# Cross-attention block followed by a top-1 routed mixture-of-experts feed-forward layer

A Trainium2 kernel in raw Bass, and a series of changes to it. Each change is traced through the code, then its result is given.

The kernel walks over groups of `QB = 4` batches in a software pipeline: sync loads `x` and `ctxT`, PE projects and attends, ACT exponentiates and copies out of PSUM, DVE normalises and adds residuals, and Pool turns the row statistics into layer-norm terms and computes page slots. Each token row, with its token number, expert and layer-norm terms, is scattered by Pool into a DRAM buffer `pages` in which every page belongs to one expert. In a second loop sync loads pages into the ring `pr` of `RING = 20` slots, DVE copies the page's expert weights into the ring `w1p` and normalises the rows, PE and ACT run the two feed-forward matmuls, and Pool scatters the finished rows to `out`. Semaphores alone order the engines: each stage waits for a cumulative count, mostly through `after`, and the page ring is handed back and forth with `page_in{g}` and `wrote{g}`. Several page-loop buffers reuse SBUF that the attention loop has finished with.

## The inputs

The reference program's inputs, by name, type and shape:

~~~text
x: float32 [128, 128, 256]
ctx_1024: float32 [128, 128, 256]
L0_xattn_Wq: float32 [256, 256]
L0_xattn_bq: float32 [256]
L0_xattn_Wk: float32 [256, 256]
L0_xattn_bk: float32 [256]
L0_xattn_Wv: float32 [256, 256]
L0_xattn_bv: float32 [256]
L0_xattn_Wo: float32 [256, 256]
L0_xattn_bo: float32 [256]
L0_ffn_router_w: float32 [32, 256]
L0_ffn_router_b: float32 [32]
L0_ffn_weights1: float32 [32, 256, 64]
L0_ffn_bias1: float32 [32, 64]
L0_ffn_weights2: float32 [32, 64, 256]
L0_ffn_bias2: float32 [32, 256]
~~~

## The kernel

This version passes the check below. Parts that the changes do not touch are left out, as marked.

~~~python
from contextlib import ExitStack
import numpy as np
import concourse.bass as bass
from concourse import mybir
F32 = mybir.dt.float32
F32R = mybir.dt.float32r
BF16 = mybir.dt.bfloat16
I32 = mybir.dt.int32
U32 = mybir.dt.uint32
ALU = mybir.AluOpType
ACT = mybir.ActivationFunctionType
AX = mybir.AxisListType
P = 128
HD = 16
QB = 4
ROW = 260
COL_TOKEN, COL_EXPERT, COL_MEAN, COL_RSTD = 256, 257, 258, 259
NOWHERE = 1 << 30
EPS = 1e-5
RING = 20
GP = 4
W1R = 10
W1C = 192
LAG = 6
DEEP = 4
AT_ONCE = 8
FIRST_PAGES = 40
SCALE = HD ** -0.5
HI_LO = ((0, 0), (0, 1), (1, 0))
ROUND = 1.5 * 2.0 ** 30
C_IDENT, C_TRI, C_MASK, C_SEL, C_DOWN, C_TOKEN, C_ONE = 0, 128, 256, 258, 262, 294, 298
C_ALL = 299
# ... lines 33 to 43 left out
def build(nc, x, ctxT, wq, wk, wv, wo, bq, bk, bv, bo, wr, rb, w1, w2, consts, out):
    NB = x.shape[0]
    D = x.shape[2]
    NQ = NB // QB
    E = wr.shape[2]
    HID = w2.shape[0] - 1
    TOKENS = NB * P
    PAGES = -(-(TOKENS // P + E) // RING) * RING
    x_q = x.rearrange("(q b) t d -> q t b d", b=QB)
    out_rows = out.rearrange("b t d -> (b t) d")
    pages = nc.dram_tensor("pages", (PAGES * P, ROW), F32).ap()
    page_view = pages.rearrange("(n p) c -> p n c", p=P)
    ctx = ExitStack()
    with ctx:
        def sb(name, shape, dt=F32):
            return ctx.enter_context(nc.sbuf_tensor(name, [P] + shape, dt))
        def ps(name):
            return ctx.enter_context(nc.psum_tensor(name, [P, 512], F32))
        def sem(name):
            return ctx.enter_context(nc.semaphore(name))
# ... lines 64 to 103 left out
        t1 = sb("t1", [QB, E])
        slot, slot_i = sb("slot", [QB]), sb("slot_i", [QB], U32)
        tok, expert = sb("tok", [QB]), sb("expert", [QB])
        empty = sb("empty", [ROW])
        w2s = sb("w2s", [E, D])
        w1s = qk[:, 0:E * (2 * HID + 1)].rearrange("p (e h) -> p e h", e=E)
        pr = arena[:, 0:RING * ROW].rearrange("p (n c) -> p n c", c=ROW)
        at_pn = RING * ROW
        pn = arena[:, at_pn:at_pn + DEEP * D].rearrange("p (n c) -> p n c", c=D)
        at_pT = at_pn + DEEP * D
        pnT = arena[:, at_pT:at_pT + DEEP * 2 * P].rearrange("p (n t) -> p n t", n=DEEP)
        at_hT = at_pT + DEEP * 2 * P
        hT = arena[:, at_hT:at_hT + DEEP * P].rearrange("p (n t) -> p n t", n=DEEP)
        at_tab = at_hT + DEEP * P
        table = arena[0:1, at_tab:at_tab + PAGES].bitcast(I32)
        w1p = xs[:, :, :, :].rearrange("p q u d -> p (q u d)")[:, 0:W1R * W1C].rearrange("p (n c) -> p n c", c=W1C)
        own_expert = "the program writes 0 or an expert's number, 0 to E - 1, into every row of every page"
        sc = [ps(f"sc{g}") for g in range(4)]
        mb = [ps("m0"), ps("m1")]
        pA, pB = ps("pA"), ps("pB")
        m1h = mb[1][:, :].bitcast(BF16)
        names = """ld_c0 ld_c1 ld_cst ld_wk ld_wq ld_wv ld_b ld_wo ld_wr ld_w1 ld_w2 fill fill0 fill1 fill2 fill3
          pool_init dve_init cst_ready mask_ready wk_hi wq_hi wv_hi wk_lo wq_lo wv_lo w2_zero ex_init
          bvT_done bvT_out bo_done bo_out rbT_done rbp_out rb4_out
          S_done T_done PV_done O_done V_done proj_done mxT_done xnT_done xn2T_done lg_done lgT_done rk_done
          exp_out V_out proj_out xnT_out xn2T_out lgs_out rk_out xn_out xn2_out
          max_out mxT_out tr_out inv_out nrm_out aT_out x2_out sq_out stat1_out agg1_out xnTl_out
          lg_out top_out eq_out pick_out idx_out hot_out scan_out slot_out
          var1_out pow1_out mr1_out rstd1_out mean2_out sq2_out eps2_out var2_out pow2_out rstd2_out
          ctx_hi ctx_out xb_out tok_out expert_out meta_out
          need_out big_out fresh_out ends_out over_out fits_out old_out
          noff_out step_out fresh_slots all_slots grew_out shift_out nxt_old room_out nxt_out own_slots slot_int
          scattered table_in page_in0 page_in1 page_in2 page_in3 page_in4 wrote0 wrote1 wrote2 wrote3 wrote4
          w1_out pn_out pT_done h_done y_done pT_out h_out po_out""".split()
        names += [f"ld_x{k}_{u}" for k in range(4) for u in range(QB)]
        S = {n: sem(n) for n in names}
        def after(eng, name, per, q, k):
            eng.wait_ge(S[name], q * per + k + 1)
        block = ctx.enter_context(nc.Block())
        def live(q):
            return 0 <= q < NQ
        def back(s, u, n):
            d, v = divmod(u - n, QB)
            return s + d, v
        def proj_bank(q, n):
            return (pA, pB, mb[0], mb[1])[n] if q == 0 else pA
        def xnT_bank(q, h):
            return sc[2 + h] if q == 0 else pA
        def chunk_of(s, u):
            return (s + 2, 0) if u == 3 else (s + 1, u + 1)
        @block.sync
        def _(sp):
            def load_x(q, u):
                sp.dma_start(xs[:, q % 4, u], x[q * QB + u]).then_inc(S[f"ld_x{q % 4}_{u}"], 16)
            def load_ctx(q, c):
                if q >= 1:
                    after(sp, "ctx_out", 1, q - 1, 0)
                sp.dma_start(cT[:, c], ctxT[q, :, c]).then_inc(S[f"ld_c{c}"], 16)
            load_ctx(0, 0)
            load_ctx(0, 1)
            sp.dma_start(wraw[:, 1], wk).then_inc(S["ld_wk"], 16)
            for u in range(QB):
                load_x(0, u)
            sp.dma_start(cst[:, :], consts).then_inc(S["ld_cst"], 16)
            sp.dma_start(wraw[:, 2], wv).then_inc(S["ld_wv"], 16)
            sp.dma_start(wraw[:, 0], wq).then_inc(S["ld_wq"], 16)
            for dst, src in ((bq_s[:, :], bq), (bk_s[:, :], bk), (bv_s[:, :], bv), (bo_s[:, :], bo), (rb_s[:, :], rb)):
                sp.dma_start(dst, src).then_inc(S["ld_b"], 16)
            sp.dma_start(wo_s[:, :, :], wo).then_inc(S["ld_wo"], 16)
            for u in range(QB):
                load_x(1, u)
            sp.dma_start(wr_s[:, :, :], wr).then_inc(S["ld_wr"], 16)
            load_ctx(1, 0)
            load_ctx(1, 1)
# ... lines 178 to 181 left out
            for u in range(QB):
                load_x(3, u)
            sp.wait_ge(S["pool_init"], 6)
            sp.dma_start(page_view[:, 0:FIRST_PAGES, :],
                         empty[:, :].unsqueeze(1).to_broadcast([P, FIRST_PAGES, ROW])).then_inc(S["fill"], 16)
            load_ctx(3, 0)
            load_ctx(3, 1)
            for q in range(NQ):
                for u in range(QB):
                    after(sp, "x2_out", 4, q, u)
                    if live(q + 4):
                        load_x(q + 4, u)
                    n = FIRST_PAGES + 4 * q + u
                    if n < PAGES:
                        sp.dma_start(page_view[:, n, :], empty[:, :]).then_inc(S[f"fill{q % 4}"], 16)
                    if u == 3 and live(q + 4):
                        load_ctx(q + 4, 0)
                    if u == 0 and q >= 1 and live(q + 3):
                        load_ctx(q + 3, 1)
                if q == 1:
                    sp.dma_start(w2s[64:P, :, :], empty[64:P, 0:D].unsqueeze(1).to_broadcast([64, E, D])).then_inc(S["w2_zero"], 16)
                if q == 5:
                    sp.wait_ge(S["w2_zero"], 16)
                    sp.dma_start(w2s[0:HID + 1, :, :], w2).then_inc(S["ld_w2"], 16)
            after(sp, "T_done", 16, NQ - 1, 15)
            sp.dma_start(w1s, w1).then_inc(S["ld_w1"], 16)
            sp.wait_ge(S["scattered"], 64 * NQ)
            with nc.allow_non_contiguous_dma(reason="one word of each page"):
                sp.dma_start(table, pages.rearrange("(n p) c -> n p c", p=P)[:, 0, COL_EXPERT:COL_EXPERT + 1]
                             .rearrange("n c -> c n").bitcast(I32)).then_inc(S["table_in"], 16)
            for n in range(0, PAGES, GP):
                g = n % RING // GP
                if n >= RING:
                    sp.wait_ge(S[f"wrote{g}"], n // RING * (16 * GP))
                sp.dma_start(pr[:, g * GP:(g + 1) * GP, :], page_view[:, n:n + GP, :]).then_inc(S[f"page_in{g}"], 16)
            for g in range(RING // GP):
                sp.wait_ge(S[f"wrote{g}"], 16 * GP * (PAGES // RING))
        @block.gpsimd
        def _(pool):
            pool.memset(half[:, :], -0.5).then_inc(S["pool_init"], 1)
            pool.memset(mx[:, :], 0.0).then_inc(S["pool_init"], 1)
# ... lines 223 to 231 left out
            last_slot, last_token = pool.to_reg(PAGES * P - 1), pool.to_reg(TOKENS - 1)
            def rstd1(q):
                r, m, g = rs1[:, q % 2, :], nm1[:, q % 2, :], ag1[:, q % 2]
                after(pool, "agg1_out", 4, q, 3)
                if q >= 2:
                    after(pool, "xn_out", 2, q - 2, 1)
                pool.tensor_scalar(r, g[:, :, 1], EPS, None, ALU.add).then_inc(S["var1_out"], 1)
                after(pool, "var1_out", 1, q, 0)
                pool.tensor_tensor(r, r, half[:, :], ALU.pow).then_inc(S["pow1_out"], 1)
                after(pool, "pow1_out", 1, q, 0)
                pool.tensor_tensor(m, g[:, :, 0], r, ALU.mult).then_inc(S["mr1_out"], 1)
                after(pool, "mr1_out", 1, q, 0)
                pool.tensor_scalar(m, m, -1.0, None, ALU.mult).then_inc(S["rstd1_out"], 1)
            def rstd2(q, h):
                r, m = row[:, q % 4, 2 * h:2 * h + 2, COL_RSTD], row[:, q % 4, 2 * h:2 * h + 2, COL_MEAN]
                after(pool, "sq_out", 4, q, 2 * h + 1)
                pool.tensor_scalar(m, m, -1.0 / D, None, ALU.mult).then_inc(S["mean2_out"], 1)
                pool.tensor_scalar(r, r, EPS, None, ALU.add).then_inc(S["eps2_out"], 1)
                after(pool, "mean2_out", 2, q, h)
                pool.tensor_tensor(sq2[:, :], m, m, ALU.mult).then_inc(S["sq2_out"], 1)
                after(pool, "sq2_out", 2, q, h)
                after(pool, "eps2_out", 2, q, h)
                pool.tensor_tensor(r, r, sq2[:, :], ALU.subtract).then_inc(S["var2_out"], 1)
                after(pool, "var2_out", 2, q, h)
                pool.tensor_tensor(r, r, half[:, 0:2], ALU.pow).then_inc(S["pow2_out"], 1)
                after(pool, "pow2_out", 2, q, h)
                pool.tensor_tensor(m, m, r, ALU.mult).then_inc(S["rstd2_out"], 1)
            def add_bo(q):
                if q == 0:
                    pool.wait_ge(S["bo_out"], 1)
                after(pool, "xn_out", 2, q, 1)
                pool.tensor_tensor(xs[:, q % 4], xs[:, q % 4], bo_s[:, :].unsqueeze(1).to_broadcast([P, QB, D]),
                                   ALU.add).then_inc(S["xb_out"], 1)
            def split(q):
                for c in range(2):
                    pool.wait_ge(S[f"ld_c{c}"], q * 16 + 16)
                if q >= 2:
                    after(pool, "V_done", 4, q - 2, 3)
                pool.tensor_copy(cHi[:, q % 2], cT[:, :, :]).then_inc(S["ctx_hi"], 1)
                after(pool, "ctx_hi", 1, q, 0)
                pool.tensor_tensor(cLo[:, q % 2], cT[:, :, :], cHi[:, q % 2].bitcast(F32), ALU.subtract).then_inc(S["ctx_out"], 1)
            def meta(q):
                if q == 0:
                    pool.wait_ge(S["ld_cst"], 16)
                    pool.tensor_copy(tok[:, :], cst[:, C_TOKEN:C_TOKEN + QB]).then_inc(S["tok_out"], 1)
                after(pool, "idx_out", 1, q, 0)
                pool.tensor_scalar(expert[:, :], idx[:, :], -1.0, float(E), ALU.mult, ALU.add).then_inc(S["expert_out"], 1)
                after(pool, "tok_out", 1, q, 0)
                pool.tensor_copy(row[:, q % 4, :, COL_TOKEN].bitcast(I32), tok[:, :])
                after(pool, "expert_out", 1, q, 0)
                pool.tensor_copy(row[:, q % 4, :, COL_EXPERT].bitcast(I32), expert[:, :]).then_inc(S["meta_out"], 1)
                pool.tensor_scalar(tok[:, :], tok[:, :], float(QB * P), None, ALU.add).then_inc(S["tok_out"], 1)
            def each(t):
                return t[:, :].unsqueeze(1).to_broadcast([P, QB, E])
            def fresh_pages(q):
                after(pool, "rk_out", 1, q, 0)
                pool.tensor_tensor(need[:, :], total, room[:, :], ALU.subtract).then_inc(S["need_out"], 1)
                after(pool, "need_out", 1, q, 0)
                pool.tensor_scalar(fresh[:, :], need[:, :], (P - 1.0) / 2, ROUND, ALU.add, ALU.add).then_inc(S["big_out"], 1)
                after(pool, "big_out", 1, q, 0)
                pool.tensor_scalar(fresh[:, :], fresh[:, :], ROUND, None, ALU.subtract).then_inc(S["fresh_out"], 1)
                pool.tensor_tensor(fits[:, :, :], rank, each(room), ALU.subtract).then_inc(S["over_out"], 1)
                after(pool, "fresh_out", 1, q, 0)
                pool.tensor_tensor(ends[:, :], fresh[:, :], room[:, :], ALU.add).then_inc(S["ends_out"], 1)
                after(pool, "over_out", 1, q, 0)
                pool.tensor_scalar(fits[:, :, :], fits[:, :, :], 0.0, None, ALU.is_ge).then_inc(S["fits_out"], 1)
                pool.tensor_tensor(slots_old[:, :, :], rank, each(nxt), ALU.add).then_inc(S["old_out"], 1)
# ... lines 299 to 314 left out
                pool.tensor_tensor(shift_d[:, :], grew[:, :], step_d[:, :], ALU.mult).then_inc(S["shift_out"], 1)
                after(pool, "all_slots", 1, q, 0)
                pool.tensor_tensor(t1[:, :, :], t1[:, :, :], hot[:, :, :], ALU.mult).then_inc(S["own_slots"], 1)
                after(pool, "shift_out", 1, q, 0)
                after(pool, "nxt_old", 1, q, 0)
                pool.tensor_tensor(nxt[:, :], nxt[:, :], shift_d[:, :], ALU.add).then_inc(S["nxt_out"], 1)
            def slots_as_integers(q):
                if q >= 1:
                    pool.wait_ge(S["scattered"], q * 64)
                after(pool, "slot_out", 1, q, 0)
                pool.tensor_copy(slot_i[:, :], slot[:, :]).then_inc(S["slot_int"], 1)
            def scatter(q):
                if q == 0:
                    pool.wait_ge(S["fill"], 16)
                if FIRST_PAGES + 4 * q < PAGES:
                    pool.wait_ge(S[f"fill{q % 4}"], q // 4 * 64 + 64)
                after(pool, "slot_int", 1, q, 0)
                after(pool, "meta_out", 1, q, 0)
                for u in range(QB):
                    pool.indirect_dma_start(
                        pages, bass.IndirectOffsetOnAxis(slot_i[:, u:u + 1], 0), row[:, q % 4, u, :], None,
                        bounds_check=last_slot, oob_is_err=False).then_inc(S["scattered"], 16)
            split(0)
            rstd1(0)
            split(1)
            for s in range(-1, NQ + 3):
                if live(s - 1):
                    rstd2(s - 1, 0)
                if live(s - 3):
                    place(s - 3)
                if live(s + 2):
                    rstd1(s + 2)
                if s >= 0 and live(s + 2):
                    split(s + 2)
                if live(s - 3):
                    slots_as_integers(s - 3)
                if live(s + 1):
                    add_bo(s + 1)
                if live(s - 3):
                    if live(s - 1):
                        after(pool, "sq_out", 4, s - 1, 3)
                    scatter(s - 3)
                if live(s - 1):
                    rstd2(s - 1, 1)
                if live(s - 2):
                    meta(s - 2)
                    fresh_pages(s - 2)
            for n in range(PAGES):
                r = n % RING
                after(pool, "po_out", 1, n, 0)
                pool.indirect_dma_start(
                    out_rows, bass.IndirectOffsetOnAxis(pr[:, r, COL_TOKEN:COL_TOKEN + 1].bitcast(U32), 0),
                    pr[:, r, 0:D], None, bounds_check=last_token, oob_is_err=False).then_inc(S[f"wrote{r // GP}"], 16)
        @block.scalar
        def _(act):
            act.wait_ge(S["ld_wk"], 16)
            act.activation(wqkv[:, 1, 0], wraw[:, 1], ACT.Copy).then_inc(S["wk_hi"], 1)
            act.wait_ge(S["ld_wv"], 16)
            act.activation(wqkv[:, 2, 0], wraw[:, 2], ACT.Copy).then_inc(S["wv_hi"], 1)
            act.wait_ge(S["ld_wq"], 16)
            act.activation(wqkv[:, 0, 0], wraw[:, 0], ACT.Copy, scale=SCALE).then_inc(S["wq_hi"], 1)
            def norm1(q, u):
                after(act, "rstd1_out", 1, q, 0)
                ins = act.activation(xn[:, u, :], xs[:, q % 4, u, :], ACT.Identity,
                                     scale=rs1[:, q % 2, u:u + 1], bias=nm1[:, q % 2, u:u + 1])
                if u % 2:
                    ins.then_inc(S["xn_out"], 1)
            def norm2(q, u):
                after(act, "rstd2_out", 2, q, u // 2)
                if u == 0:
                    after(act, "sq_out", 4, q, 2)
                ins = act.activation(xn2[:, u, :], row[:, q % 4, u, 0:D], ACT.Identity,
                                     scale=row[:, q % 4, u, COL_RSTD:COL_RSTD + 1],
                                     bias=row[:, q % 4, u, COL_MEAN:COL_MEAN + 1])
                if u % 2:
                    ins.then_inc(S["xn2_out"], 1)
            def squares(q, u):
                after(act, "x2_out", 4, q, u)
                act.activation(xn2[:, 2 * (u // 3), :], row[:, q % 4, u, 0:D], ACT.Square, scale=D ** -0.5,
                               accum_out=row[:, q % 4, u, COL_RSTD:COL_RSTD + 1]).then_inc(S["sq_out"], 1)
            def xnT_copy(q, h):
                after(act, "xnT_done", 2, q, h)
                act.activation(xnT[:, 0, :, 2 * P * h:2 * P * (h + 1)], xnT_bank(q, h)[:, :].rearrange("p (c t) -> p c t", c=2),
                               ACT.Copy).then_inc(S["xnT_out"], 1)
            def xn2T_copy(q, h):
                after(act, "xn2T_done", 2, q, h)
                act.activation(xn2T[:, :, 2 * P * h:2 * P * (h + 1)], pA[:, :].rearrange("p (c t) -> p c t", c=2),
                               ACT.Copy).then_inc(S["xn2T_out"], 1)
            def exps(q, u):
                for g in range(4):
                    after(act, "T_done", 16, q, 4 * u + g)
                    act.activation(pt[:, u % 2, g].rearrange("p i k -> p (i k)"), sc[g][:, :], ACT.Exp).then_inc(S["exp_out"], 1)
            def v_copy(q, u):
                after(act, "V_done", 4, q, u)
                act.activation(vs[:, q % 2, u, :, 0:HD], sc[0][:, 0:D].rearrange("p (h d) -> p h d", d=HD),
                               ACT.Copy).then_inc(S["V_out"], 1)
            def proj_copy(q, n):
                after(act, "proj_done", 4, q, n)
                c = n % 2
                if n < 2:
                    ins = act.activation(kT[:, q % 2, c], proj_bank(q, n)[:, :], ACT.Identity, bias=bk_s[:, c:c + 1])
                else:
                    for m in range(2):
                        ins = act.activation(qM[:, q % 2, m, c], proj_bank(q, n)[:, :], ACT.Identity,
                                             scale=cst[:, C_MASK + m:C_MASK + m + 1], bias=bqm[:, m, c:c + 1])
                ins.then_inc(S["proj_out"], 1)
            def logits_copy(q):
                after(act, "lg_done", 1, q, 0)
                act.activation(lgs[:, :], sc[1][:, 0:P], ACT.Identity, bias=rbp[:, 0:1]).then_inc(S["lgs_out"], 1)
            def logits_across(q):
                after(act, "lgT_done", 1, q, 0)
                if q >= 1:
                    after(act, "eq_out", 1, q - 1, 0)
                act.activation(lg[:, :, :].rearrange("p u e -> p (u e)"), sc[1][:, 0:P], ACT.Copy).then_inc(S["lg_out"], 1)
            def rank_copy(q):
                after(act, "rk_done", 1, q, 0)
                if q >= 1:
                    after(act, "own_slots", 1, q - 1, 0)
                act.activation(rks[:, :], sc[1][:, 0:(QB + 1) * E], ACT.Copy).then_inc(S["rk_out"], 1)
            act.wait_ge(S["ld_b"], 80)
            for s in range(-2, NQ + 2):
                for u in range(QB):
# ... lines 437 to 440 left out
                    q2, u2 = back(s, u, 2)
                    if s == -2 and u == 2:
                        for v in range(QB):
                            norm1(0, v)
                    if u == 0 and s >= 0 and live(s + 1):
                        norm1(s + 1, 2)
                    if u == 1 and live(s - 1):
                        norm2(s - 1, 1)
                    if u == 3 and s >= -1 and live(s + 2):
                        norm1(s + 2, 0)
                    if live(q2):
                        squares(q2, u2)
                    if live(s):
                        exps(s, u)
                    if u == 2 and live(s - 1):
                        norm2(s - 1, 2)
                    if live(s + 1):
                        v_copy(s + 1, u)
                    if u == 3 and live(s - 1):
                        if s == 1:
                            act.wait_ge(S["rbp_out"], 1)
                        logits_copy(s - 1)
                    if u == 0 and live(s - 2):
# ... lines 464 to 468 left out
                    if u == 2 and live(s - 1):
                        norm2(s - 1, 3)
                    if u == 3 and s >= -1 and live(s + 2):
                        norm1(s + 2, 1)
# ... lines 473 to 479 left out
            def pnT_copy(n):
                after(act, "pT_done", 1, n, 0)
                act.activation(pnT[:, n % DEEP, :], sc[n % 2][:, 0:256], ACT.Copy).then_inc(S["pT_out"], 1)
            def h_copy(n):
                after(act, "h_done", 1, n, 0)
                act.activation(hT[0:HID, n % DEEP, :], sc[2 + n % 2][0:HID, 0:P], ACT.Relu,
                               bias=w1p[0:HID, n % W1R, 2 * HID:2 * HID + 1]).then_inc(S["h_out"], 1)
            for n in range(PAGES + 2):
                if n < PAGES:
# ... lines 489 to 492 left out
        def _(dve):
# ... lines 494 to 497 left out
            def own(name, value, ins):
                ins.then_inc(S[name], 1)
                dve.wait_ge(S[name], value)
            def stats1(q, batches):
                if batches[0] == 0 and q >= 2:
                    after(dve, "rstd1_out", 1, q - 2, 0)
                if q >= 1:
                    after(dve, "agg1_out", 4, q - 1, batches[-1])
                for u in batches:
                    dve.wait_ge(S[f"ld_x{q % 4}_{u}"], q // 4 * 16 + 16)
                    dve.bn_stats(st1[:, u, :], xs[:, q % 4, u, :]).then_inc(S["stat1_out"], 1)
                for u in batches:
                    after(dve, "stat1_out", 4, q, u)
                    dve.bn_aggr(ag1[:, q % 2, u, :], st1[:, u, :]).then_inc(S["agg1_out"], 1)
            def maxima(q, u, half_):
                after(dve, "S_done", 8, q, 2 * u + half_)
                for i in range(2):
                    g = 2 * half_ + i
                    ins = dve.tensor_reduce(mx[:, 32 * g:32 * g + 4], mb[i][:, :].rearrange("p (h k) -> p h k", h=4), AX.X, ALU.max)
                ins.then_inc(S["max_out"], 1)
            def residual(q, u):
# ... lines 519 to 523 left out
                dve.scalar_tensor_tensor(row[:, q % 4, u, 0:D], pB[:, 0:D], 1.0, xs[:, q % 4, u, :], ALU.mult, ALU.add,
                                         accum_out=row[:, q % 4, u, COL_MEAN:COL_MEAN + 1]).then_inc(S["x2_out"], 1)
            def mxT_copy(q, u):
                after(dve, "mxT_done", 4, q, u)
                dve.tensor_copy(mxT[:, :], m1h[:, 0:P]).then_inc(S["mxT_out"], 1)
            def xnT_lo(q, h):
                after(dve, "xnT_out", 2, q, h)
                hi, lo = (xnT[:, n, :, 2 * P * h:2 * P * (h + 1)] for n in range(2))
                dve.tensor_tensor(lo, xnT_bank(q, h)[:, :].rearrange("p (c t) -> p c t", c=2), hi.bitcast(F32),
                                  ALU.subtract).then_inc(S["xnTl_out"], 1)
            def normalise(q, u):
                after(dve, "PV_done", 4, q, u)
                dve.transpose(tr[:, :], pB[:, :]).then_inc(S["tr_out"], 1)
                after(dve, "tr_out", 4, q, u)
                dve.reciprocal(inv[:, :], tr[:, :].rearrange("p (k r) -> p k r", r=32)[:, :, HD]).then_inc(S["inv_out"], 1)
                after(dve, "inv_out", 4, q, u)
                dve.tensor_tensor(nrm[:, :].rearrange("p (k m d) -> p m k d", m=2, d=HD),
                                  tr[:, :].rearrange("p (m k r) -> p m k r", m=2, r=32)[:, :, :, 0:HD],
                                  inv[:, :].rearrange("p (m k) -> p m k", m=2).unsqueeze(3).to_broadcast([P, 2, 8, HD]),
                                  ALU.mult).then_inc(S["nrm_out"], 1)
                after(dve, "nrm_out", 4, q, u)
                dve.transpose(aT[:, :, :].rearrange("p c t -> p (c t)"), nrm[:, :]).then_inc(S["aT_out"], 1)
            def over_e(t):
                return t[:, :].unsqueeze(2).to_broadcast([P, QB, E])
            def best(q):
                after(dve, "lg_out", 1, q, 0)
                own("top_out", q + 1, dve.tensor_reduce(top[:, :], lg[:, :, :], AX.X, ALU.max))
                dve.tensor_tensor(eq[:, :, :], lg[:, :, :], over_e(top), ALU.is_equal).then_inc(S["eq_out"], 1)
            def choose(q):
                down = cst[:, C_DOWN:C_DOWN + E].unsqueeze(1).to_broadcast([P, QB, E])
                after(dve, "eq_out", 1, q, 0)
                own("pick_out", q + 1, dve.tensor_tensor(eq[:, :, :], eq[:, :, :], down, ALU.mult))
                if q >= 1:
                    after(dve, "expert_out", 1, q - 1, 0)
                own("idx_out", q + 1, dve.tensor_reduce(idx[:, :], eq[:, :, :], AX.X, ALU.max))
                if q >= 1:
                    after(dve, "own_slots", 1, q - 1, 0)
                dve.tensor_tensor(hot[:, :, :], down, over_e(idx), ALU.is_equal).then_inc(S["hot_out"], 1)
# ... lines 562 to 565 left out
            def slot_sum(q):
                after(dve, "own_slots", 1, q, 0)
                if q >= 1:
                    after(dve, "slot_int", 1, q - 1, 0)
                dve.tensor_reduce(slot[:, :], t1[:, :, :], AX.X, ALU.add).then_inc(S["slot_out"], 1)
            def low(w):
                dve.wait_ge(S[("wq_hi", "wk_hi", "wv_hi")[w]], 1)
                dve.scalar_tensor_tensor(wqkv[:, w, 1], wraw[:, w], SCALE if w == 0 else 1.0, wqkv[:, w, 0].bitcast(F32),
                                         ALU.mult, ALU.subtract).then_inc(S[("wq_lo", "wk_lo", "wv_lo")[w]], 1)
            def query_masks():
                dve.wait_ge(S["ld_b"], 16 * 5)
                for m in range(2):
                    ins = dve.tensor_scalar(bqm[:, m, :], bq_s[:, :], cst[:, C_MASK + m:C_MASK + m + 1], SCALE, ALU.mult, ALU.mult)
                ins.then_inc(S["mask_ready"], 1)
                dve.tensor_copy(rb4[:, :, :], rb_s[:, :].unsqueeze(1).to_broadcast([P, QB, E])).then_inc(S["rb4_out"], 1)
            def biases():
                dve.wait_ge(S["bvT_done"], 1)
                dve.tensor_copy(bvT[:, :, :].rearrange("p c t -> p (c t)"), pB[:, 0:2 * P]).then_inc(S["bvT_out"], 1)
                dve.wait_ge(S["rbT_done"], 1)
                dve.tensor_copy(rbp[:, :], sc[3][:, 0:1]).then_inc(S["rbp_out"], 1)
            def output_bias():
                dve.wait_ge(S["bo_done"], 1)
                dve.tensor_tensor(bo_s[:, :], bo_s[:, :], pB[:, 0:D], ALU.add).then_inc(S["bo_out"], 1)
            stats1(0, (0, 1, 2, 3))
            dve.wait_ge(S["ld_cst"], 16)
            dve.tensor_copy(ident_b[:, :], cst[:, C_IDENT:C_IDENT + P])
            dve.tensor_copy(tri_b[:, :], cst[:, C_TRI:C_TRI + P])
# ... lines 593 to 597 left out
            for s in range(-2, NQ + 3):
                for u in range(QB):
# ... lines 600 to 604 left out
                    if live(q2):
                        residual(q2, u2)
                    if live(s):
                        mxT_copy(s, u)
                    if u < 2 and live(s + 1):
                        xnT_lo(s + 1, u)
                    if u == 2 and live(s - 2):
                        choose(s - 2)
                    if s == 0 and u == 0:
                        output_bias()
                    if live(q1):
                        normalise(q1, u1)
                    if live(qn):
                        maxima(qn, un, 0)
                    if s == -1 and u == 3:
                        biases()
                    if u == 0:
                        if live(s + 3):
                            stats1(s + 3, (0,))
                        if live(s - 3):
                            slot_sum(s - 3)
                    if u == 1 and live(s - 2):
                        best(s - 2)
                    if u == 2 and live(s + 3):
                        stats1(s + 3, (1, 2))
                    if u == 3:
                        if live(s + 3):
                            stats1(s + 3, (3,))
                        if live(s - 2):
                            scan(s - 2)
            def page_norm(n, e):
                r = n % RING
                if n >= W1R:
                    after(dve, "h_out", 1, n - W1R, 0)
                dve.tensor_copy(w1p[:, n % W1R, 0:2 * HID + 1], w1s[:, bass.ds(e, 1), :].rearrange("p e h -> p (e h)")).then_inc(S["w1_out"], 1)
                if r % GP == 0:
                    dve.wait_ge(S[f"page_in{r // GP}"], n // RING * 16 + 16)
                if n >= DEEP:
                    after(dve, "pT_done", 1, n - DEEP, 0)
                dve.tensor_scalar(pn[:, n % DEEP, :], pr[:, r, 0:D], pr[:, r, COL_RSTD:COL_RSTD + 1],
                                  pr[:, r, COL_MEAN:COL_MEAN + 1], ALU.mult, ALU.add).then_inc(S["pn_out"], 1)
            def page_out(n):
                r = n % RING
                after(dve, "y_done", 1, n, 0)
                dve.scalar_tensor_tensor(pr[:, r, 0:D], mid[n % 4][:, 0:D], 0.0, pr[:, r, 0:D], ALU.max, ALU.add).then_inc(S["po_out"], 1)
            mid = [mb[0], mb[1], pA, pB]
            dve.memset(w1p[:, :, 2 * HID + 1:W1C], 0.0)
            dve.tensor_copy(hT[64:P, :, :].rearrange("p n t -> p (n t)"),
                            cst[64:P, C_ONE:C_ONE + 1].to_broadcast([64, DEEP * P])).then_inc(S["ex_init"], 1)
            dve.wait_ge(S["ld_w1"], 16)
            dve.wait_ge(S["table_in"], 16)
            for n in range(PAGES + LAG):
                if n < PAGES:
                    if n % AT_ONCE == 0:
                        _, experts = nc.values_load_multi_w_load_instructions(table[0:1, n:n + AT_ONCE], engines=(mybir.EngineType.DVE,), min_val=0, max_val=E - 1, skip_runtime_bounds_check_because=own_expert)
                    page_norm(n, experts[n % AT_ONCE])
                if n >= LAG:
                    page_out(n - LAG)
        @block.tensor
        def _(pe):
            ident = cst[:, C_IDENT:C_IDENT + P]
            def transposes(q, h, src, name):
                bank = xnT_bank(q, h) if name == "xnT_done" else pA
                for c in range(2):
                    for v in range(2):
# ... lines 670 to 680 left out
            def values(q, u):
                for i in range(2):
                    for a, b in HI_LO:
                        ins = pe.matmul(sc[0][:, 0:D], (cHi, cLo)[a][:, q % 2, i, u * P:(u + 1) * P], wqkv[:, 2, b, i, :],
                                        start=(i == 0 and (a, b) == HI_LO[0]), stop=(i == 1 and (a, b) == HI_LO[-1]))
                ins.then_inc(S["V_done"], 1)
            def scores_for_max(q, u, half_):
                for j in range(4):
# ... lines 689 to 697 left out
            def scores(q, u):
                for c in range(2):
                    for g in range(4):
                        rows = slice(32 * g, 32 * g + 32)
                        dst = sc[g][:, :].rearrange("p (m c t) -> p c m t", m=2, c=2)[:, c]
                        pe.matmul(dst, kT[rows, q % 2, c, u * P:(u + 1) * P], qM[rows, q % 2, :, c, u * P:(u + 1) * P],
                                  start=(c == 0), stop=False, skip_group_check=True)
# ... lines 705 to 735 left out
            def ranks(q):
# ... lines 737 to 744 left out
                ins.then_inc(S["rk_done"], 1)
            def biases():
                pe.wait_ge(S["ld_b"], 80)
                for c in range(2):
                    ins = pe.transpose(pB[:, c * P:(c + 1) * P], bv_s[:, c * P:(c + 1) * P], ident)
                ins.then_inc(S["bvT_done"], 1)
                pe.wait_ge(S["rb4_out"], 1)
                pe.transpose(sc[3][:, 0:P], rb4[:, :, :].rearrange("p u e -> p (u e)"), ident).then_inc(S["rbT_done"], 1)
            def output_bias():
                pe.wait_ge(S["ld_wo"], 16)
                pe.wait_ge(S["bvT_out"], 1)
                for i in range(2):
                    ins = pe.matmul(pB[:, 0:D], bvT[:, i, :], wo_s[:, i, :], start=(i == 0), stop=(i == 1))
                ins.then_inc(S["bo_done"], 1)
# ... lines 759 to 762 left out
            for s in range(-2, NQ + 2):
                for u in range(QB):
# ... lines 765 to 769 left out
                    if live(s):
# ... lines 771 to 774 left out
                        if u == 0 and live(s - 2):
                            after(pe, "lgs_out", 1, s - 2, 0)
                        if u == 1 and live(s - 2):
                            after(pe, "lg_out", 1, s - 2, 0)
                        if u == 3 and live(s - 2):
                            after(pe, "rk_out", 1, s - 2, 0)
                        if s == 0 and u == 0:
                            pe.wait_ge(S["rbp_out"], 1)
                        scores(s, u)
                    if u < 2 and live(s + 1):
                        if live(bq_) and s >= 0:
                            after(pe, "proj_out", 4, bq_, bn)
                        after(pe, "xn_out", 2, s + 1, u)
                        transposes(s + 1, u, xn, "xnT_done")
# ... lines 789 to 793 left out
                    if s == 0 and u == 0:
                        output_bias()
                    if live(s):
                        max_transpose(s, u)
# ... lines 798 to 861 left out
            def page_first(n):
                after(pe, "w1_out", 1, n, 0)
                after(pe, "pT_out", 1, n, 0)
                if n >= 2:
                    after(pe, "h_out", 1, n - 2, 0)
                for i in range(2):
                    ins = pe.matmul(sc[2 + n % 2][:, 0:P], w1p[:, n % W1R, i * HID:i * HID + P],
                                    pnT[:, n % DEEP, i * P:(i + 1) * P], start=(i == 0), stop=(i == 1))
                ins.then_inc(S["h_done"], 1)
            def page_second(n, e):
                if n >= 4:
                    after(pe, "po_out", 1, n - 4, 0)
                after(pe, "h_out", 1, n, 0)
                pe.matmul(mid[n % 4][:, 0:D], hT[:, n % DEEP, :], w2s[:, bass.ds(e, 1), :].rearrange("p e d -> p (e d)"),
                          start=True, stop=True).then_inc(S["y_done"], 1)
            mid = [mb[0], mb[1], pA, pB]
            pe.wait_ge(S["ex_init"], 1)
            pe.wait_ge(S["ld_w2"], 16)
            pe.wait_ge(S["table_in"], 16)
            for n in range(PAGES + 4):
                if n < PAGES:
                    page_transpose(n)
                if 2 <= n < PAGES + 2:
                    page_first(n - 2)
                if n >= 4:
                    if (n - 4) % AT_ONCE == 0:
                        _, experts = nc.values_load_multi_w_load_instructions(table[0:1, n - 4:n - 4 + AT_ONCE], engines=(mybir.EngineType.PE,), min_val=0, max_val=E - 1, skip_runtime_bounds_check_because=own_expert)
                    page_second(n - 4, experts[(n - 4) % AT_ONCE])
def kernel(**inputs):
    import concourse.bacc as bacc
    from concourse.bass_utils import run_bass_kernel_spmd
    a = {k: np.asarray(v) for k, v in inputs.items()}
    x, c = a["x"], a["ctx_1024"]
    nb, t, d = x.shape
    def columns(w):
        return w.T.reshape(d // P, P, -1).transpose(1, 0, 2)
    def per_feature(v):
        return v.reshape(d // P, P).T
    def on_all(v):
        return np.broadcast_to(v, (P,) + v.shape)
    w1, w2 = a["L0_ffn_weights1"], a["L0_ffn_weights2"]
    e, _, hid = w1.shape
    b1 = np.concatenate([a["L0_ffn_bias1"].T, np.zeros((P - hid, e), np.float32)], 0)[:, :, None]
    arrays = {
        "x_in": x,
        "ctxT": c.reshape(nb // QB, QB, t, d // P, P).transpose(0, 4, 3, 1, 2).reshape(nb // QB, P, d // P, QB * t),
        "wq": columns(a["L0_xattn_Wq"]), "wk": columns(a["L0_xattn_Wk"]),
        "wv": columns(a["L0_xattn_Wv"]), "wo": columns(a["L0_xattn_Wo"]),
        "bq": per_feature(a["L0_xattn_bq"]), "bk": per_feature(a["L0_xattn_bk"]),
        "bv": on_all(a["L0_xattn_bv"]), "bo": on_all(a["L0_xattn_bo"]),
        "wr": columns(a["L0_ffn_router_w"]), "rb": on_all(a["L0_ffn_router_b"]),
        "w1": np.concatenate([w1.reshape(e, d // P, P, hid).transpose(2, 0, 1, 3).reshape(P, e, -1), b1], 2),
        "w2": np.concatenate([w2, a["L0_ffn_bias2"][:, None, :]], 1).transpose(1, 0, 2),
        "consts": constants(),
    }
    arrays = {k: np.ascontiguousarray(v) for k, v in arrays.items()}
    nc = bacc.Bacc("TRN2", target_bir_lowering=False, num_devices=1)
    args = [nc.dram_tensor(k, v.shape, mybir.dt.from_np(v.dtype), kind="ExternalInput").ap() for k, v in arrays.items()]
    args.append(nc.dram_tensor("out", x.shape, F32, kind="ExternalOutput").ap())
    build(nc, *args)
    r = run_bass_kernel_spmd(nc, [arrays], core_ids=[0])
    return r.results[0]["out"]
~~~

## The check

Each version is built for the chip and then run in the instruction-level simulator with its race detector on. The run must end, and the outputs must be finite and agree with the reference within bounds. A version can fail by a data race (a PSUM bank conflict among them), a semaphore race, a deadlock, NaN or inf, wrong values, a read of memory that it has not written, or a refusal by the build. The simulator fills memory that was never written with NaN and refuses most reads of bytes that still belong to an earlier tile.

## Change 1, to the kernel above

~~~diff
--- before.py
+++ after.py
@@ -18,7 +18,7 @@
 NOWHERE = 1 << 30
 EPS = 1e-5
 RING = 20
-GP = 4
+GP = 2
 W1R = 10
 W1C = 192
 LAG = 6
@@ -133,9 +133,10 @@
           ctx_hi ctx_out xb_out tok_out expert_out meta_out
           need_out big_out fresh_out ends_out over_out fits_out old_out
           noff_out step_out fresh_slots all_slots grew_out shift_out nxt_old room_out nxt_out own_slots slot_int
-          scattered table_in page_in0 page_in1 page_in2 page_in3 page_in4 wrote0 wrote1 wrote2 wrote3 wrote4
+          scattered table_in
           w1_out pn_out pT_done h_done y_done pT_out h_out po_out""".split()
         names += [f"ld_x{k}_{u}" for k in range(4) for u in range(QB)]
+        names += [f"page_in{g}" for g in range(RING // GP)] + [f"wrote{g}" for g in range(RING // GP)]
         S = {n: sem(n) for n in names}
         def after(eng, name, per, q, k):
             eng.wait_ge(S[name], q * per + k + 1)
@@ -189,6 +190,8 @@
             for q in range(NQ):
                 for u in range(QB):
                     after(sp, "x2_out", 4, q, u)
+                    if u == 3 and q >= 2:
+                        after(sp, "scattered", 64, q - 2, 63)
                     if live(q + 4):
                         load_x(q + 4, u)
                     n = FIRST_PAGES + 4 * q + u
@@ -638,7 +641,7 @@
                     after(dve, "h_out", 1, n - W1R, 0)
                 dve.tensor_copy(w1p[:, n % W1R, 0:2 * HID + 1], w1s[:, bass.ds(e, 1), :].rearrange("p e h -> p (e h)")).then_inc(S["w1_out"], 1)
                 if r % GP == 0:
-                    dve.wait_ge(S[f"page_in{r // GP}"], n // RING * 16 + 16)
+                    dve.wait_ge(S[f"page_in{r // GP}"], (n // RING + 1) * (16 * GP))
                 if n >= DEEP:
                     after(dve, "pT_done", 1, n - DEEP, 0)
                 dve.tensor_scalar(pn[:, n % DEEP, :], pr[:, r, 0:D], pr[:, r, COL_RSTD:COL_RSTD + 1],
~~~

The change sets `GP` to 2, derives the `page_in` and `wrote` names from `RING // GP`, raises DVE's `page_in` threshold, and adds a `scattered` wait to the sync loop. Two things are to be checked: whether the increments one load gives `page_in{g}` reach the value `page_norm` waits for on each ring turn, and whether the `scattered` wait depends only on work that sync's later DMAs do not feed.

`sp.dma_start(pr[:, g * GP:(g + 1) * GP, :], ...)` still moves a whole group in one DMA and adds 16 to `page_in{g}`. Group 0 is loaded at n = 0 and next at n = 20. `page_norm(0)` waits for `(0 + 1) * (16 * 2)` = 32, so it needs the load of n = 20. Sync issues that load only after `wrote0` >= 32. Pool adds to `wrote0` only after `po_out` >= 1, which DVE gives in `page_out(0)`, issued at n = `LAG` = 6, behind `page_norm(0)`. DVE has 16 of 32 and waits for sync, sync waits for Pool, and Pool waits for DVE.

In round q the `scattered` wait asks for 64 * (q - 1), completed by `scatter(q - 2)` in Pool's step q + 1. Held behind it are `load_x(q + 4, 3)`, for `stats1` at DVE's step q + 1, u == 3, and `load_ctx(q + 4, 0)`, for Pool's step q + 2. The `slot_sum(q - 2)` that feeds the scatter runs at u == 0. That place is sound; the circle on `page_in0` stops the page loop at its first page.

Verdict: it deadlocks.

Result: the version deadlocked.

~~~text
DeadlockException: Deadlock detected!
simulate(): machine quiescent with 26 timeline(s) still parked — deadlock:
  core 0 I-11323: parked on SemWait { wait: SyncWait { sync_type: semaphore, id: 235, ant_name: Some("page_in0"), wait_mode: sem_ge_imm, wait_value: Some(32), wait_reg: None }, receive_overhead_ns: 7 }
  core 0 I-25469: parked on DeviceAcquire { device: Engine { engine: PE, component: WAIT_STAGE }, role: OTHER, parts: DeviceParts { mask: 65535, mode: 0 } }
  core 0 I-25469: parked on SemWait { wait: SyncWait { sync_type: semaphore, id: 212, ant_name: Some("pn_out"), wait_mode: sem_ge_imm, wait_value: Some(1), wait_reg: None }, receive_overhead_ns: 29 }
  core 0 I-25470: parked on DeviceAcquire { device: Engine { engine: PE, component: WAIT_STAGE }, role: OTHER, parts: DeviceParts { mask: 65535, mode: 0 } }
[cut]
~~~

## Change 2, to the kernel above

This one passes the check and is taken as given; a later change starts from it.

~~~diff
--- before.py
+++ after.py
@@ -133,9 +133,10 @@
           ctx_hi ctx_out xb_out tok_out expert_out meta_out
           need_out big_out fresh_out ends_out over_out fits_out old_out
           noff_out step_out fresh_slots all_slots grew_out shift_out nxt_old room_out nxt_out own_slots slot_int
-          scattered table_in page_in0 page_in1 page_in2 page_in3 page_in4 wrote0 wrote1 wrote2 wrote3 wrote4
+          scattered table_in
           w1_out pn_out pT_done h_done y_done pT_out h_out po_out""".split()
         names += [f"ld_x{k}_{u}" for k in range(4) for u in range(QB)]
+        names += [f"page_in{g}" for g in range(RING // GP)] + [f"wrote{g}" for g in range(RING // GP)]
         S = {n: sem(n) for n in names}
         def after(eng, name, per, q, k):
             eng.wait_ge(S[name], q * per + k + 1)
@@ -189,6 +190,8 @@
             for q in range(NQ):
                 for u in range(QB):
                     after(sp, "x2_out", 4, q, u)
+                    if u == 3 and q >= 2:
+                        after(sp, "scattered", 64, q - 2, 63)
                     if live(q + 4):
                         load_x(q + 4, u)
                     n = FIRST_PAGES + 4 * q + u
@@ -213,7 +216,8 @@
                 g = n % RING // GP
                 if n >= RING:
                     sp.wait_ge(S[f"wrote{g}"], n // RING * (16 * GP))
-                sp.dma_start(pr[:, g * GP:(g + 1) * GP, :], page_view[:, n:n + GP, :]).then_inc(S[f"page_in{g}"], 16)
+                for k in range(GP):
+                    sp.dma_start(pr[:, g * GP + k, :], page_view[:, n + k, :]).then_inc(S[f"page_in{g}"], 16)
             for g in range(RING // GP):
                 sp.wait_ge(S[f"wrote{g}"], 16 * GP * (PAGES // RING))
         @block.gpsimd
@@ -638,7 +642,7 @@
                     after(dve, "h_out", 1, n - W1R, 0)
                 dve.tensor_copy(w1p[:, n % W1R, 0:2 * HID + 1], w1s[:, bass.ds(e, 1), :].rearrange("p e h -> p (e h)")).then_inc(S["w1_out"], 1)
                 if r % GP == 0:
-                    dve.wait_ge(S[f"page_in{r // GP}"], n // RING * 16 + 16)
+                    dve.wait_ge(S[f"page_in{r // GP}"], (n // RING + 1) * (16 * GP))
                 if n >= DEEP:
                     after(dve, "pT_done", 1, n - DEEP, 0)
                 dve.tensor_scalar(pn[:, n % DEEP, :], pr[:, r, 0:D], pr[:, r, COL_RSTD:COL_RSTD + 1],
~~~

## Change 3, to the kernel above

This one passes the check and is taken as given; some later changes start from it.

~~~diff
--- before.py
+++ after.py
@@ -318,16 +318,15 @@
                 after(pool, "shift_out", 1, q, 0)
                 after(pool, "nxt_old", 1, q, 0)
                 pool.tensor_tensor(nxt[:, :], nxt[:, :], shift_d[:, :], ALU.add).then_inc(S["nxt_out"], 1)
-            def slots_as_integers(q):
-                if q >= 1:
-                    pool.wait_ge(S["scattered"], q * 64)
-                after(pool, "slot_out", 1, q, 0)
-                pool.tensor_copy(slot_i[:, :], slot[:, :]).then_inc(S["slot_int"], 1)
             def scatter(q):
                 if q == 0:
                     pool.wait_ge(S["fill"], 16)
                 if FIRST_PAGES + 4 * q < PAGES:
                     pool.wait_ge(S[f"fill{q % 4}"], q // 4 * 64 + 64)
+                if q >= 1:
+                    pool.wait_ge(S["scattered"], q * 64)
+                after(pool, "slot_out", 1, q, 0)
+                pool.tensor_copy(slot_i[:, :], slot[:, :]).then_inc(S["slot_int"], 1)
                 after(pool, "slot_int", 1, q, 0)
                 after(pool, "meta_out", 1, q, 0)
                 for u in range(QB):
@@ -346,16 +345,12 @@
                     rstd1(s + 2)
                 if s >= 0 and live(s + 2):
                     split(s + 2)
+                if live(s - 1):
+                    rstd2(s - 1, 1)
                 if live(s - 3):
-                    slots_as_integers(s - 3)
+                    scatter(s - 3)
                 if live(s + 1):
                     add_bo(s + 1)
-                if live(s - 3):
-                    if live(s - 1):
-                        after(pool, "sq_out", 4, s - 1, 3)
-                    scatter(s - 3)
-                if live(s - 1):
-                    rstd2(s - 1, 1)
                 if live(s - 2):
                     meta(s - 2)
                     fresh_pages(s - 2)
@@ -444,16 +439,14 @@
                             norm1(0, v)
                     if u == 0 and s >= 0 and live(s + 1):
                         norm1(s + 1, 2)
-                    if u == 1 and live(s - 1):
-                        norm2(s - 1, 1)
+                    if u in (1, 2) and live(s - 1):
+                        norm2(s - 1, u)
                     if u == 3 and s >= -1 and live(s + 2):
                         norm1(s + 2, 0)
                     if live(q2):
                         squares(q2, u2)
                     if live(s):
                         exps(s, u)
-                    if u == 2 and live(s - 1):
-                        norm2(s - 1, 2)
                     if live(s + 1):
                         v_copy(s + 1, u)
                     if u == 3 and live(s - 1):
@@ -608,8 +601,6 @@
                         mxT_copy(s, u)
                     if u < 2 and live(s + 1):
                         xnT_lo(s + 1, u)
-                    if u == 2 and live(s - 2):
-                        choose(s - 2)
                     if s == 0 and u == 0:
                         output_bias()
                     if live(q1):
@@ -625,6 +616,7 @@
                             slot_sum(s - 3)
                     if u == 1 and live(s - 2):
                         best(s - 2)
+                        choose(s - 2)
                     if u == 2 and live(s + 3):
                         stats1(s + 3, (1, 2))
                     if u == 3:
@@ -648,6 +640,7 @@
                 after(dve, "y_done", 1, n, 0)
                 dve.scalar_tensor_tensor(pr[:, r, 0:D], mid[n % 4][:, 0:D], 0.0, pr[:, r, 0:D], ALU.max, ALU.add).then_inc(S["po_out"], 1)
             mid = [mb[0], mb[1], pA, pB]
+            after(dve, "V_done", 4, NQ - 1, 3)
             dve.memset(w1p[:, :, 2 * HID + 1:W1C], 0.0)
             dve.tensor_copy(hT[64:P, :, :].rearrange("p n t -> p (n t)"),
                             cst[64:P, C_ONE:C_ONE + 1].to_broadcast([64, DEEP * P])).then_inc(S["ex_init"], 1)
~~~

## Change 4, on top of change 3

~~~diff
--- before.py
+++ after.py
@@ -23,7 +23,7 @@
 W1C = 192
 LAG = 6
 DEEP = 4
-AT_ONCE = 8
+AT_ONCE = 4
 FIRST_PAGES = 40
 SCALE = HD ** -0.5
 HI_LO = ((0, 0), (0, 1), (1, 0))
@@ -640,7 +640,6 @@
                 after(dve, "y_done", 1, n, 0)
                 dve.scalar_tensor_tensor(pr[:, r, 0:D], mid[n % 4][:, 0:D], 0.0, pr[:, r, 0:D], ALU.max, ALU.add).then_inc(S["po_out"], 1)
             mid = [mb[0], mb[1], pA, pB]
-            after(dve, "V_done", 4, NQ - 1, 3)
             dve.memset(w1p[:, :, 2 * HID + 1:W1C], 0.0)
             dve.tensor_copy(hT[64:P, :, :].rearrange("p n t -> p (n t)"),
                             cst[64:P, C_ONE:C_ONE + 1].to_broadcast([64, DEEP * P])).then_inc(S["ex_init"], 1)
~~~

The change sets `AT_ONCE` to 4 and removes DVE's `V_done` wait ahead of the `w1p` memset. Two things are to be checked: whether every read and load of the `xs` bytes under `w1p` is ordered before that memset by the remaining waits, and whether each page on DVE and PE still takes its own entry of `table` through `experts`.

`w1p` covers 10 * 192 = 1920 columns of `xs`, whose group slots hold 4 * 256 = 1024 each. Every `load_x` is awaited by `stats1` through `ld_x`. ACT's `norm1` reads end in `xn_out`, which `add_bo` awaits before Pool rewrites `xs`. DVE's `slot_sum(NQ - 1)`, in step NQ + 2, waits for `own_slots` >= NQ, which Pool gives in its own step NQ + 2; the last `add_bo` is in step NQ - 2. The Trainium skill's "GPSIMD Engine Reference" has each core take its next instruction after finishing its share of the one before, so every `add_bo` is done by then. The `residual` reads are DVE's own, and DVE's waits for its own `top_out`, `pick_out` and `idx_out` of group NQ - 1 come after them and ahead of the memset. `V_done` follows `values`, which reads `cHi`, `cLo` and `wqkv`, none of these bytes. The `hT` copy behind it loses no order either: Pool reaches that `own_slots` after `rstd2(NQ - 1, 1)`, which waits for `squares(NQ - 1, 3)`, and ACT issues that after `v_copy(NQ - 1, 3)` has waited for the same `V_done`.

DVE loads `table[0:1, n:n + AT_ONCE]` when n % 4 == 0 and uses `experts[n % AT_ONCE]`, entry n. PE loads four from n - 4 when (n - 4) % 4 == 0 and uses `experts[(n - 4) % AT_ONCE]`, entry n - 4. `PAGES` is a multiple of 20, so groups of four divide it and each page takes its own expert.

Verdict: it passes the check.

Result: the version passed the check.

## Change 5, on top of change 4

~~~diff
--- before.py
+++ after.py
@@ -19,7 +19,7 @@
 EPS = 1e-5
 RING = 20
 GP = 4
-W1R = 10
+W1R = 5
 W1C = 192
 LAG = 6
 DEEP = 4
@@ -116,8 +116,7 @@
         hT = arena[:, at_hT:at_hT + DEEP * P].rearrange("p (n t) -> p n t", n=DEEP)
         at_tab = at_hT + DEEP * P
         table = arena[0:1, at_tab:at_tab + PAGES].bitcast(I32)
-        w1p = xs[:, :, :, :].rearrange("p q u d -> p (q u d)")[:, 0:W1R * W1C].rearrange("p (n c) -> p n c", c=W1C)
-        own_expert = "the program writes 0 or an expert's number, 0 to E - 1, into every row of every page"
+        w1p = cT[:, :, :].rearrange("p c t -> p (c t)")[:, 0:W1R * W1C].rearrange("p (n c) -> p n c", c=W1C)
         sc = [ps(f"sc{g}") for g in range(4)]
         mb = [ps("m0"), ps("m1")]
         pA, pB = ps("pA"), ps("pB")
@@ -640,6 +639,7 @@
                 after(dve, "y_done", 1, n, 0)
                 dve.scalar_tensor_tensor(pr[:, r, 0:D], mid[n % 4][:, 0:D], 0.0, pr[:, r, 0:D], ALU.max, ALU.add).then_inc(S["po_out"], 1)
             mid = [mb[0], mb[1], pA, pB]
+            after(dve, "ctx_out", 1, NQ - 1, 0)
             dve.memset(w1p[:, :, 2 * HID + 1:W1C], 0.0)
             dve.tensor_copy(hT[64:P, :, :].rearrange("p n t -> p (n t)"),
                             cst[64:P, C_ONE:C_ONE + 1].to_broadcast([64, DEEP * P])).then_inc(S["ex_init"], 1)
@@ -648,7 +648,7 @@
             for n in range(PAGES + LAG):
                 if n < PAGES:
                     if n % AT_ONCE == 0:
-                        _, experts = nc.values_load_multi_w_load_instructions(table[0:1, n:n + AT_ONCE], engines=(mybir.EngineType.DVE,), min_val=0, max_val=E - 1, skip_runtime_bounds_check_because=own_expert)
+                        _, experts = nc.values_load_multi_w_load_instructions(table[0:1, n:n + AT_ONCE], engines=(mybir.EngineType.DVE,), min_val=0, max_val=E - 1)
                     page_norm(n, experts[n % AT_ONCE])
                 if n >= LAG:
                     page_out(n - LAG)
@@ -876,9 +876,9 @@
                 if 2 <= n < PAGES + 2:
                     page_first(n - 2)
                 if n >= 4:
-                    if (n - 4) % AT_ONCE == 0:
-                        _, experts = nc.values_load_multi_w_load_instructions(table[0:1, n - 4:n - 4 + AT_ONCE], engines=(mybir.EngineType.PE,), min_val=0, max_val=E - 1, skip_runtime_bounds_check_because=own_expert)
-                    page_second(n - 4, experts[(n - 4) % AT_ONCE])
+                    if n % AT_ONCE == 0:
+                        _, experts = nc.values_load_multi_w_load_instructions(table[0:1, n - 4:n - 4 + AT_ONCE], engines=(mybir.EngineType.PE,), min_val=0, max_val=E - 1)
+                    page_second(n - 4, experts[n % AT_ONCE])
 def kernel(**inputs):
     import concourse.bacc as bacc
     from concourse.bass_utils import run_bass_kernel_spmd
~~~

The change places a five-slot `w1p` on `cT` behind a `ctx_out` wait, enables the runtime bounds checks on expert numbers, and rewrites PE's `experts` index. Two things are to be checked: whether `ctx_out` of the last group orders every load and read of `cT` before DVE writes `w1p`, and whether `h_out` of page `n - 5` can arrive before `page_norm(n)` without later DVE work.

`cT` holds two chunks of 512 columns, 1024 in all, and `w1p` takes 5 * 192 = 960. Sync fills it with `load_ctx`, and `split(q)` waits for both `ld_c0` and `ld_c1` at `q * 16 + 16`. `split` reads it twice on Pool: the copy to `cHi`, whose `ctx_hi` is awaited, and the subtraction into `cLo`, which gives `ctx_out`. `load_ctx` is issued only for live groups, so group NQ - 1 is the last. DVE waits for `ctx_out` >= NQ before the memset, which puts both loads and both reads of that group ahead of it.

`page_norm(n)` waits for `h_out` >= n - 4. DVE has then issued `page_norm` up to n - 1 and `page_out` up to n - 7. PE's index n - 3 runs `page_transpose(n - 3)` and `page_first(n - 5)`, after `page_second(n - 8)`, which needs `po_out` of n - 12. ACT's `h_copy(n - 5)` needs `h_done` alone. No later DVE work is involved. With `AT_ONCE = 4`, n % 4 equals (n - 4) % 4, so PE's index picks the same entry, and the numbers checked are 0 to E - 1 by construction.

Verdict: it passes the check.

Result: the version passed the check.

## Change 6, on top of change 2

~~~diff
--- before.py
+++ after.py
@@ -18,7 +18,7 @@
 NOWHERE = 1 << 30
 EPS = 1e-5
 RING = 20
-GP = 4
+GP = 2
 W1R = 10
 W1C = 192
 LAG = 6
~~~

The change sets `GP` to 2, so the page ring has ten groups of two pages. Two things are to be checked: whether `page_in{g}` reaches DVE's threshold only when both pages of the group's current turn have landed in `pr`, and whether sync's `wrote{g}` waits count both stores of a group before its slots are reloaded.

With `GP = 2`, `RING // GP` gives ten groups, and the names are generated for g = 0 to 9. Sync issues two loads per group, into `pr[:, g * 2, :]` and `pr[:, g * 2 + 1, :]`, each adding 16 to `page_in{g}`. DVE waits at even r for `(n // RING + 1) * 32`. The Trainium skill's "DMA: Bandwidth & Descriptors" says only a DMA's full 16 means its data landed, so with one page unfinished the count stays below 32. The next turn's loads cannot fill the gap: they wait for `wrote{g}`, hence for `po_out` of both pages, hence for work DVE issues after this wait. The odd page needs no wait of its own.

Pool adds 16 to `wrote{r // GP}` per page, so one turn adds 2 * 16 = 32. Before reloading at n >= 20 sync waits for `n // RING * (16 * GP)`: 32 at the second turn, 64 at the third. Each needs both stores of every earlier turn. Stores of the coming turn need the reload first, so they cannot count early. The closing wait, `16 * GP * (PAGES // RING)`, covers all turns.

Verdict: it passes the check.

Result: the version passed the check.

## Change 7, on top of change 3

~~~diff
--- before.py
+++ after.py
@@ -333,8 +333,8 @@
                     pool.indirect_dma_start(
                         pages, bass.IndirectOffsetOnAxis(slot_i[:, u:u + 1], 0), row[:, q % 4, u, :], None,
                         bounds_check=last_slot, oob_is_err=False).then_inc(S["scattered"], 16)
+            rstd1(0)
             split(0)
-            rstd1(0)
             split(1)
             for s in range(-1, NQ + 3):
                 if live(s - 1):
@@ -364,10 +364,10 @@
         def _(act):
             act.wait_ge(S["ld_wk"], 16)
             act.activation(wqkv[:, 1, 0], wraw[:, 1], ACT.Copy).then_inc(S["wk_hi"], 1)
+            act.wait_ge(S["ld_wq"], 16)
+            act.activation(wqkv[:, 0, 0], wraw[:, 0], ACT.Copy, scale=SCALE).then_inc(S["wq_hi"], 1)
             act.wait_ge(S["ld_wv"], 16)
             act.activation(wqkv[:, 2, 0], wraw[:, 2], ACT.Copy).then_inc(S["wv_hi"], 1)
-            act.wait_ge(S["ld_wq"], 16)
-            act.activation(wqkv[:, 0, 0], wraw[:, 0], ACT.Copy, scale=SCALE).then_inc(S["wq_hi"], 1)
             def norm1(q, u):
                 after(act, "rstd1_out", 1, q, 0)
                 ins = act.activation(xn[:, u, :], xs[:, q % 4, u, :], ACT.Identity,
@@ -389,7 +389,7 @@
                                accum_out=row[:, q % 4, u, COL_RSTD:COL_RSTD + 1]).then_inc(S["sq_out"], 1)
             def xnT_copy(q, h):
                 after(act, "xnT_done", 2, q, h)
-                act.activation(xnT[:, 0, :, 2 * P * h:2 * P * (h + 1)], xnT_bank(q, h)[:, :].rearrange("p (c t) -> p c t", c=2),
+                act.activation(xnT[:, 0, :, 2 * P * h:2 * P * (h + 1)], pA[:, :].rearrange("p (c t) -> p c t", c=2),
                                ACT.Copy).then_inc(S["xnT_out"], 1)
             def xn2T_copy(q, h):
                 after(act, "xn2T_done", 2, q, h)
@@ -407,10 +407,10 @@
                 after(act, "proj_done", 4, q, n)
                 c = n % 2
                 if n < 2:
-                    ins = act.activation(kT[:, q % 2, c], proj_bank(q, n)[:, :], ACT.Identity, bias=bk_s[:, c:c + 1])
+                    ins = act.activation(kT[:, q % 2, c], pA[:, :], ACT.Identity, bias=bk_s[:, c:c + 1])
                 else:
                     for m in range(2):
-                        ins = act.activation(qM[:, q % 2, m, c], proj_bank(q, n)[:, :], ACT.Identity,
+                        ins = act.activation(qM[:, q % 2, m, c], pA[:, :], ACT.Identity,
                                              scale=cst[:, C_MASK + m:C_MASK + m + 1], bias=bqm[:, m, c:c + 1])
                 ins.then_inc(S["proj_out"], 1)
             def logits_copy(q):
@@ -640,7 +640,6 @@
                 after(dve, "y_done", 1, n, 0)
                 dve.scalar_tensor_tensor(pr[:, r, 0:D], mid[n % 4][:, 0:D], 0.0, pr[:, r, 0:D], ALU.max, ALU.add).then_inc(S["po_out"], 1)
             mid = [mb[0], mb[1], pA, pB]
-            after(dve, "V_done", 4, NQ - 1, 3)
             dve.memset(w1p[:, :, 2 * HID + 1:W1C], 0.0)
             dve.tensor_copy(hT[64:P, :, :].rearrange("p n t -> p (n t)"),
                             cst[64:P, C_ONE:C_ONE + 1].to_broadcast([64, DEEP * P])).then_inc(S["ex_init"], 1)
~~~

The change makes `xnT_copy` and `proj_copy` always read `pA`, swaps two startup pairs on Pool and ACT, and removes DVE's `V_done` wait. Two things are to be checked: whether the reordered `rstd1(0)`, `split(0)` and weight conversions wait only on work that can finish without them, and whether PE writes `pA` for every `xnT_done` and `proj_done` those copies follow, including `q == 0`.

`rstd1(0)` waits for `agg1_out` of group 0, from `stats1(0, (0, 1, 2, 3))`, which DVE issues ahead of `low`, on loads sync sends before any wait. `split(0)` needs only `ld_c0` and `ld_c1`, sync's first two DMAs. The `wq` and `wv` loads precede sync's first wait, the one in `load_ctx(1, 0)`. The startup swaps close no circle.

PE's `transposes` writes `bank = xnT_bank(q, h)`, and for q == 0 that is `sc[2 + h]`; `xnT_copy(0, h)` now reads `pA` instead. `xnT_lo` still subtracts that copy from `xnT_bank(q, h)`, so high and low parts together still sum to the tile, up to rounding. The projections have no such second term. `proj_bank(0, n)` names `pA`, `pB`, `mb[0]`, `mb[1]`, the banks `proj_copy` read in the version it starts from. After `proj_done` of n = 1, 2 and 3 it now reads `pA` each time. So `kT[:, 0, 1]` misses the result in `pB`, and both chunks of `qM` miss those in `mb[0]` and `mb[1]`. For q >= 1 the banks agree. The first four batches attend with wrong queries and half-wrong keys, so their outputs are wrong.

Verdict: it gives wrong values.

Result: the version gave wrong values.

~~~text
output 0 (128, 128, 256): relative error 2.653e-02 (under 2e-2 is asked for); farthest at (0, 89, 94): 0.34837254881858826 for 1.5230258703231812
~~~

## Change 8, on top of change 6

~~~diff
--- before.py
+++ after.py
@@ -642,7 +642,7 @@
                     after(dve, "h_out", 1, n - W1R, 0)
                 dve.tensor_copy(w1p[:, n % W1R, 0:2 * HID + 1], w1s[:, bass.ds(e, 1), :].rearrange("p e h -> p (e h)")).then_inc(S["w1_out"], 1)
                 if r % GP == 0:
-                    dve.wait_ge(S[f"page_in{r // GP}"], (n // RING + 1) * (16 * GP))
+                    dve.wait_ge(S[f"page_in{r // GP}"], n // RING * 16 + 16)
                 if n >= DEEP:
                     after(dve, "pT_done", 1, n - DEEP, 0)
                 dve.tensor_scalar(pn[:, n % DEEP, :], pr[:, r, 0:D], pr[:, r, COL_RSTD:COL_RSTD + 1],
~~~

The change sets DVE's `page_in` threshold in `page_norm` to `n // RING * 16 + 16`, without the factor `GP`. Two things are to be checked: whether reaching that value on the first turn means both of a group's page DMAs have landed in `pr`, and whether on later turns it can be reached only by loads of that turn.

In the version it starts from, `GP` is 2 and sync issues two DMAs per group, each with `.then_inc(S[f"page_in{g}"], 16)`, with no wait between them on the first turn. The first brings `page_in0` to 16 and the second to 32. `page_norm(0)` now waits for `0 // 20 * 16 + 16` = 16. Either DMA alone supplies that count, and so do partial completions of both: the Trainium skill's "DMA: Bandwidth & Descriptors" warns that two DMAs in flight on one semaphore fill each other's count. DVE can then read `pr[:, 0, :]` before page 0 has landed, and `page_norm(1)` has no wait of its own since 1 % 2 is not 0. The wait does not say which load met it, on the chip as in the simulator.

On the second turn, n = 20, the threshold is 32, a value the first turn's two loads already left behind. `page_norm(20)` would pass with no reload of slot 0 at all. That is a second fault of the same line, but the wait at n = 0 comes first in DVE's program, so the semaphore race on `page_in0` is met there.

Verdict: it fails with a semaphore race.

Result: the version failed with a semaphore race.

~~~text
SemaphoreRace: DVE (I-11403) waits for semaphore $235 page_in0 >= 16, which can be met by SP (I-604) (incremented it to 16) and also by SP (I-605) (incremented it to 32): on hardware the wait may pass after either.
~~~
